# A change to a kernel

A Trainium2 kernel in raw Bass. Each change is traced through the code before it is run; then its result is given, and at the end why.

## The inputs

From the reference program:

~~~python
kernel_name = 'mk_xattn_seq_d2_seqx_r2_98df86'
~~~

The reference program's inputs, by name, type and shape:

~~~text
x: float32 [16, 256, 512]
ctx_1024: float32 [16, 256, 512]
mask_BxSxS2_bk0: bool [16, 256, 256]
L0_xattn_qn_w: float32 [512]
L0_xattn_qn_b: float32 [512]
L0_xattn_cn_w: float32 [512]
L0_xattn_cn_b: float32 [512]
L0_xattn_n2_w: float32 [512]
L0_xattn_n2_b: float32 [512]
L0_xattn_q_w: float32 [512, 512]
L0_xattn_kv_w: float32 [512, 1024]
L0_xattn_proj_w: float32 [512, 512]
L0_xattn_proj_b: float32 [512]
L0_xattn_fc1_w: float32 [512, 2048]
L0_xattn_fc1_b: float32 [2048]
L0_xattn_fc2_w: float32 [2048, 512]
L0_xattn_fc2_b: float32 [512]
L1_xattn_Wq1: float32 [16, 512, 32]
L1_xattn_Wk1: float32 [16, 512, 32]
L1_xattn_Wv1: float32 [16, 512, 32]
L1_xattn_Wq2: float32 [16, 512, 32]
L1_xattn_Wk2: float32 [16, 512, 32]
L1_xattn_Wv2: float32 [16, 512, 32]
L1_xattn_ln1_g: float32 [512]
L1_xattn_ln1_b: float32 [512]
L1_xattn_ln2_g: float32 [512]
L1_xattn_ln2_b: float32 [512]
L1_xattn_ln3_g: float32 [512]
L1_xattn_ln3_b: float32 [512]
L1_xattn_fc1_w: float32 [512, 512]
L1_xattn_fc1_b: float32 [512]
L1_xattn_fc2_w: float32 [512, 512]
L1_xattn_fc2_b: float32 [512]
~~~

## The kernel

This version passes the check below. Parts that the changes do not touch are left out, as marked.

~~~python
import math
from contextlib import ExitStack
import numpy as np
import concourse.bass as bass
from concourse import mybir
F32 = mybir.dt.float32
F32R = mybir.dt.float32r
BF16 = mybir.dt.bfloat16
I32 = mybir.dt.int32
U8 = mybir.dt.uint8
ALU = mybir.AluOpType
ACT = mybir.ActivationFunctionType
AX_X = mybir.AxisListType.X
P = 128
B, S, C = 16, 256, 512
# ... lines 16 to 19 left out
TT = S // P
# ... lines 21 to 32 left out
class Chain:
# ... lines 34 to 41 left out
    def done(self, ins):
        ins.then_inc(self.sem, 1)
        self.k += 1
# ... lines 45 to 83 left out
class Common:
    def __init__(self, nc):
# ... lines 86 to 92 left out
        self.keep = r("rows_that_count", [P, B * TT])
# ... lines 94 to 114 left out
def attention_phase(nc, kind, x_src, ctx_src, mask_src, dst, mats, vecs, common, last):
# ... lines 116 to 133 left out
    ident, keep = common.ident, common.keep
# ... lines 135 to 138 left out
    if masked_ctx:
        x_in = rest("x_in", [P, TT, C])
# ... lines 141 to 174 left out
    else:
# ... lines 176 to 178 left out
        x_in = rest("x_in", [P, TT, C])
# ... lines 180 to 214 left out
    if cross:
        m0 = r("m0", [P, TT])
# ... lines 217 to 240 left out
    where = dict(zip(
# ... lines 242 to 244 left out
        banks(nc, kind, {
            "mask": ("scores0", "scores1", "scores2", "scores3", "probsT", "attended", "work0", "work1"),
            "causal": ("scores0", "scores1", "work1", "attended", "scores2", "scores3", "work0", "probsT"),
            "cross": ("scores0", "scores1", "work0", "attended", "scores2", "scores3", "work1", "probsT")}[kind])))
# ... lines 249 to 286 left out
    def sync(sp):
        def load_rows(b, first=False):
# ... lines 289 to 295 left out
            if by_quads:
                for q in range(QUADS):
                    sp.dma_start(x_in[q * QUAD:(q + 1) * QUAD].rearrange("p t (a f) -> p (t a) f", f=P),
                                 quadrant_tokens(x_src, b, q)).then_inc(s["x_loaded"], IT)
            else:
                sp.dma_start(x_in[:], tokens(x_src, b)).then_inc(s["x_loaded"], IT)
# ... lines 302 to 312 left out
        def rows_to_see(b):
# ... lines 314 to 316 left out
            sp.dma_start(x_in[:], tokens(x_src, b)).then_inc(s["x_loaded"], IT)
# ... lines 318 to 327 left out
        def normed_by_quads(b):
            hold(sp, s["x_ready"], 4 * (b + 1), s)
            for to, t in zip(normed_at, (x_in, c_in)):
# ... lines 331 to 401 left out
        def turn(b, prev=True, nxt=True, after=True, late=True):
            ending = cross and not nxt
            if ending and b == B - 1:
                sp.wait_ge(s["t_ps"], NP * B)
                sp.wait_ge(s["x_seen"], B)
                sp.dma_start(x_in[:], tokens(x_src, B - 1)).then_inc(s["last_loaded"], IT)
# ... lines 408 to 438 left out
        yield from turn(0, prev=False, late=False)
# ... lines 440 to 447 left out
        yield from turn(B, nxt=False, after=False)
# ... lines 449 to 454 left out
    def gpsimd(pool):
# ... lines 456 to 483 left out
        def normalise(b):
# ... lines 485 to 487 left out
            for i in range(4):
                t = (x_in if i < 2 else c_in)[:, i % 2]
# ... lines 490 to 530 left out
            ins.then_inc(s["e0_in"], 1)
        def power(b, i):
            n = n_norms * (b - 1) + i + 1
            pool.wait_ge(s["lnvar"], n)
            pool.tensor_tensor(rstd[i][:], rstd[i][:], common.half[:, 0:TT], ALU.pow).then_inc(s["lnrstd"], 1)
            hold(pool, s["lnrstd"], n, s)
        def residual(b, res=res):
            hold(pool, s["post_ps"], 2 * b, s)
            for t in range(TT):
                pool.tensor_tensor(res[:, t], res[:, t], g_rep[:], ALU.mult).then_inc(s["res_gained"], 1)
            for t in range(TT):
                pool.wait_ge(s["res_gained"], TT * (b - 1) + t + 1)
                ins = pool.tensor_tensor(res[:, t], res[:, t], b_rep[:], ALU.add)
            ins.then_inc(s["res_shifted"], 1)
        def last_norm(b):
            i = n_norms - 1
            power(b, i)
            if causal:
                hold(pool, stored, IT * (b - 1) + 1, s)
            for t in range(TT):
                ins = pool.tensor_scalar(y[:, t], (y if cross else res)[:, t], minus_mean[i][:, t:t + 1],
                                         rstd[i][:, t:t + 1], ALU.add, ALU.mult)
                ins.then_inc(s["normed"], 1)
            pool.wait_ge(s["normed"], TT * b)
            if causal:
                pool.sem_inc(s["res_free"], 1)
        def last_gain(b):
            gain, shift = (g3, b3) if cross else (g_rep, b_rep)
            for t in range(TT):
                pool.tensor_tensor(y[:, t], y[:, t], gain[:], ALU.mult).then_inc(s["gained"], 1)
            for t in range(TT):
                pool.wait_ge(s["gained"], TT * (b - 1) + t + 1)
                ins = pool.tensor_tensor(y[:, t], y[:, t], shift[:], ALU.add)
            ins.then_inc(s["out_ready"], 1)
            pool.wait_ge(s["out_ready"], b)
        def turn(b, prev=True, cur=True, nxt=True):
            if masked_ctx:
                if nxt:
                    normalise(b + 1)
                elif cur:
                    yield ROOM
                if prev:
                    add_bias(b)
                if nxt:
                    gain(b + 1, 0)
                    gain(b + 1, 1)
                    gain(b + 1, 2)
                    turned_hi(b + 1, 0)
                    turned_hi(b + 1, 1)
                    gain(b + 1, 3)
                    turned_hi(b + 1, 2)
                    turned_hi(b + 1, 3)
                if not cur:
                    yield ROOM
                return
            if causal:
                if cur:
                    query0(b, 1)
                    query0(b, 2)
                    if not nxt:
                        yield ROOM
                else:
                    yield ROOM
                    yield ROOM
                if cur:
                    query0(b, 3)
                if nxt:
                    query0(b + 1, 0)
                if prev:
                    last_norm(b)
                if not nxt:
                    yield ROOM
                if prev:
                    last_gain(b)
                return
# ... lines 606 to 614 stand in the diff
                                       ).then_inc(s["tail_rstd"], 1)
                return
            if prev:
                query0(b, 2)
            if nxt and prev:
                masked_context(b + 1)
            if prev:
                power(b, 0)
            if prev:
                query0(b, 3)
                residual(b)
            if not prev:
                matrix_hi(3)
                matrix_hi(4)
            if nxt:
                query0(b + 1, 0)
                query0(b + 1, 1)
            if prev and nxt:
                last_norm(b)
                last_gain(b)
        if masked_ctx:
            half = common.half[:, 0:TT]
            pool.wait_ge(s["first_var"], 1)
            pool.tensor_tensor(rstd[:, 0:TT], rstd[:, 0:TT], half, ALU.pow).then_inc(s["first_rstd"], 1)
            pool.wait_ge(s["first_rstd"], 1)
            pool.tensor_tensor(first_bias[:], minus_mean[:, 0:TT], rstd[:, 0:TT], ALU.mult).then_inc(s["first_rstd"], 1)
            pool.wait_ge(s["var_ready"], 1)
            pool.tensor_tensor(rstd[:, TT:], rstd[:, TT:], half, ALU.pow).then_inc(s["rstd_ready"], 1)
            pool.wait_ge(s["rstd_ready"], 1)
            for t in range(TT):
                pool.tensor_scalar(c_in[:, t], c_in[:, t], minus_mean[:, TT + t:TT + t + 1],
                                   rstd[:, TT + t:TT + t + 1], ALU.add, ALU.mult).then_inc(s["x_ready"], 2)
            for k in range(NP):
                turned_hi(0, k)
            constants()
            yield OPENED
        if causal:
            yield OPENING
            query0(0, 0)
            yield OPENED
        if cross:
            masked_context(0)
            yield OPENING
            query0(0, 0)
            yield OPENING
            query0(0, 1)
            yield OPENING
            masked_context(1)
            query0(0, 2)
            yield OPENING
            query0(0, 3)
            yield OPENED
        if masked_ctx:
            pool.wait_ge(s["columns_ready"], 1)
            pool.wait_ge(s["bias_loaded"], IT)
        yield from turn(0, prev=False)
        if not masked_ctx:
            pool.wait_ge(s["vec_loaded"], IT * NV)
        with pool.Fori(1, B - 1) as b:
            yield from turn(b)
        if lengths:
            pool.wait_ge(common.s["past_causal" if cross else "past_mlp"], 4)
            last.clear()
        yield from turn(B - 1, nxt=False)
        yield from turn(B, cur=False, nxt=False)
        if cross:
            pool.wait_ge(common.s["past_cross"], 4)
            s.clear()
    def scalar(act):
        def matrix_hi(i, quarters=range(KC)):
            act.wait_ge(s[f"stage_loaded{i}"], IT)
            for k in quarters:
                act.activation(W[i][:, 0, k], raw[i][:, k], ACT.Copy, scale=-SCALE if i == 0 else 1.0
                               ).then_inc(s["w_hi_done"], 1)
        def turned(b, k):
# ... lines 690 to 737 left out
        def attended(b, c, n=1):
            act.wait_ge(s["av_done"], KC * b + c + n)
            act.wait_ge(s["nan_done"], KC * b + c + n)
            for i in range(n):
                at = S * ((c + i) % 2)
                act.activation(OT[(c + i) % 2][:], O[:, at:at + S], ACT.Identity,
                               bias=nan0[:, (c + i) % KC:(c + i) % KC + 1]).then_inc(s["ot_done"], 1)
# ... lines 745 to 838 left out
        def causal_turn(b, prev, cur, nxt):
# ... lines 840 to 850 left out
            if cur and prev:
                attended(b, -2, 2)
            elif prev:
                attended(b, -1)
            if cur:
# ... lines 856 to 901 left out
                attended(b, 0, 2)
# ... lines 903 to 912 left out
            if cur:
# ... lines 914 to 921 left out
                if not nxt:
                    attended(b, 2)
# ... lines 924 to 934 left out
        def cross_end(b):
            copy(b, -1)
            attended(b, -1)
# ... lines 938 to 940 left out
        def cross_turn(b, prev, cur, nxt):
# ... lines 942 to 946 left out
            if prev:
                attended(b, -2, 2)
# ... lines 949 to 997 left out
            if cur:
                copy(b, 9)
                attended(b, 0, 2)
# ... lines 1001 to 1008 left out
            if cur:
# ... lines 1010 to 1014 left out
                if not nxt:
                    attended(b, 2)
# ... lines 1017 to 1033 left out
        if masked_ctx:
            act.wait_ge(s["first_rstd"], 2)
            for t in range(TT):
                act.activation(x_in[:, t], x_in[:, t], ACT.Identity, scale=rstd[:, t:t + 1],
# ... lines 1038 to 1097 left out
    def vector(dve):
        head = {"mask": 6, "causal": 9, "cross": 13}[kind]
        per = {"mask": 4, "causal": 13, "cross": 19}[kind]
        chain = Chain(dve, s["chain"], head, per)
# ... lines 1102 to 1107 left out
        def turn_over(b, k):
# ... lines 1109 to 1139 left out
            dve.transpose(turned_rows(b, k).rearrange("p c (a j) -> p c a j", j=QUAD),
                          x_in[:].rearrange("p t (a i c) -> p c (t a) i", a=4, c=KC)[:, 2 * k:2 * k + 2]
                          ).then_inc(s["t_ps"], 1)
        def front(b):
            dve.wait_ge(s["x_loaded"], IT * (b + 1))
            if masked_ctx and isinstance(b, int) and b == 0:
                for i, sem in enumerate((s["first_var"], s["var_ready"])):
# ... lines 1147 to 1149 left out
                    for t in range(TT):
                        ins = dve.bn_stats(stats[:, TT * i + t, :], (c_in if i else x_in)[:, t])
# ... lines 1152 to 1159 left out
            elif masked_ctx:
                dve.wait_ge(s["c_loaded"], IT * (b + 1))
                for i in range(4):
                    ins = dve.bn_stats(stats[:, i, :], (x_in if i < 2 else c_in)[:, i % 2])
                chain.done(ins)
# ... lines 1165 to 1167 left out
                chain.done(ins)
# ... lines 1169 to 1171 left out
            else:
                chain.done(dve.tensor_reduce(big[:], x_in[:], AX_X, ALU.max, apply_absolute_value=True))
# ... lines 1174 to 1194 left out
        def cuts(b, c):
# ... lines 1196 to 1203 left out
            chain.done(dve.reciprocal(nan0[:, one], lens[:, one]))
# ... lines 1205 to 1231 left out
        def over_sums(b, p):
            dve.wait_ge(s["exp_done"], UNITS * b + 2 * HC * (p + 1))
            chain.done(dve.reciprocal(rs[:], sums[:, p]))
            chain.wait()
            dve.tensor_copy(rs32[:], rs[:].unsqueeze(3).to_broadcast([P, TT, 2 * HC, DH])).then_inc(s["rs_done"], 1)
        def normed(b, p):
# ... lines 1238 to 1241 left out
        def attended(b, c, n=1):
            dve.wait_ge(s["z_ps"], KC * b + c + n)
            c = c % KC
            some, at = slice(HC * (c % 2), HC * (c % 2 + n)), S * (c % 2)
            own = rs[:, :, some]
            chain.done(dve.reciprocal(own, sums[:, c // 2, :, some]))
            chain.wait()
            chain.done(dve.tensor_tensor(own, own, m_cur[:].unsqueeze(2).to_broadcast([P, TT, HC * n]), ALU.mult))
            chain.wait()
            dve.tensor_tensor(z[:, :, c * P:(c + n) * P].rearrange("p t (h d) -> p t h d", h=HC * n),
                              O[:, at:at + n * S].rearrange("p (t h d) -> p t h d", t=TT, h=HC * n),
                              own.unsqueeze(3).to_broadcast([P, TT, HC * n, DH]), ALU.mult).then_inc(s["z_done"], n)
        def ln_var(b, i):
            for t in range(TT):
                ins = dve.bn_aggr(mv[:, t, :], stats[:, t, :])
            chain.done(ins)
            chain.wait()
            dve.tensor_scalar(minus_mean[i][:], mv[:, :, 0], -1.0, None, ALU.mult)
            dve.tensor_scalar(rstd[i][:], mv[:, :, 1], EPS, None, ALU.add).then_inc(s["lnvar"], 1)
# ... lines 1261 to 1269 left out
        def shift_parts():
            dve.wait_ge(s["vec_loaded"], IT * NV)
            dve.wait_ge(s["stage_loaded3"], IT)
            chain.done(dve.tensor_scalar(shift[:], raw[3][:, 0], gb_col[:, 1, 0:1], None, ALU.mult))
            for k in range(1, KC):
# ... lines 1275 to 1277 left out
                if k < KC - 1:
                    chain.done(ins)
# ... lines 1280 to 1283 left out
        def add_z(b):
# ... lines 1285 to 1288 left out
            chain.done(ins)
        def row_stats():
# ... lines 1291 to 1293 left out
            chain.done(ins)
# ... lines 1295 to 1323 left out
        def fed(b, t):
            if t == 0:
                dve.wait_ge(stored, IT * (b - 1) + 1)
                dve.wait_ge(s["res_shifted"], b)
            dve.wait_ge(s["proj_ps"], TT * (b - 1) + t + 1)
            dve.tensor_tensor(y[:, t], W0[:], f2b[:], ALU.add).then_inc(s["proj_read"], 1)
            dve.wait_ge(s["proj_read"], TT * (b - 1) + t + 2)
            chain.done(dve.scalar_tensor_tensor(out=y[:, t], in0=y[:, t], scalar=m0[:, t:t + 1],
                                                in1=res[:, t], op0=ALU.mult, op1=ALU.add))
            chain.wait()
            chain.done(dve.bn_stats(stats[:, t, :], y[:, t]))
            if t == TT - 1:
                chain.hold(s)
                dve.sem_inc(s["res_free"], 1)
        def rows_kept(b):
            chain.done(dve.tensor_copy(m_cur[:], m_next[:]))
            if causal:
                chain.done(dve.tensor_copy(keep[:, bass.ds(b * TT, TT)], m_next[:]))
            chain.hold(s)
        def mask_turn(b, prev, cur, nxt, after=True):
# ... lines 1344 to 1351 left out
            if prev:
                normed(b, -1)
# ... lines 1354 to 1382 left out
            normed(b, 0)
# ... lines 1384 to 1412 left out
                dve.sem_inc(s["chain"], 2)
                chain.k += 2
        def causal_turn(b, prev, cur, nxt):
# ... lines 1416 to 1429 left out
            if cur and prev:
                attended(b, -2, 2)
            elif prev:
                attended(b, -1)
# ... lines 1434 to 1442 left out
            if not cur:
# ... lines 1444 to 1446 left out
                ln_var(b, 0)
# ... lines 1448 to 1473 left out
            if prev:
                row_stats()
                ln_var(b, 0)
            attended(b, 0, 2)
# ... lines 1478 to 1490 left out
            else:
                yield ROOM
                attended(b, 2)
# ... lines 1494 to 1500 left out
        def cross_turn(b, prev, cur, nxt, after):
# ... lines 1502 to 1508 left out
            if prev:
                attended(b, -2, 2)
            if cur and prev:
                rows_kept(b)
            if nxt and prev:
                rows_seen(b + 1)
            if prev:
                add_z(b)
            if cur and prev:
                minima(b, 1)
            if prev:
                row_stats()
                ln_var(b, 0)
            if cur:
                cuts(b, 2)
            if prev:
                normed_rows(b)
            if cur:
                qk_lo(b, 3)
            if nxt and not prev:
                turned(b + 1, 0)
                turned(b + 1, 1)
                shift_parts()
            if cur:
                minima(b, 2, (0, 1))
            if nxt and prev:
                turned(b + 1, 0)
            if prev:
                post_lo(b, 0)
                post_lo(b, 1)
            if cur:
                minima(b, 2, (2, 3))
            if nxt and prev:
                turned(b + 1, 1)
            if prev:
                chain.done(dve.tensor_copy(m0[:], keep[:, bass.ds((b - 1) * TT, TT)]))
                chain.wait()
            if nxt and not prev:
                turned(b + 1, 2)
                turned(b + 1, 3)
            if cur:
                cuts(b, 3)
            if nxt and prev:
                turn_over(b + 1, 2)
            if prev:
                hidden_parts(b, 0)
            if nxt and prev:
                turn_over(b + 1, 3)
            if nxt and prev:
                turned(b + 1, 2)
                turned(b + 1, 3)
            if cur:
                attended(b, 0, 2)
            if cur and prev:
                minima(b, 3, (0, 1))
            if prev:
                hidden_parts(b, 1)
            else:
                shift_through()
                matrix_lo(3)
            if cur:
                minima(b, 3, (2, 3) if prev else range(HC))
            if nxt and not prev:
                matrix_lo(4, (0, 1))
                qk_lo(b + 1, 0)
                matrix_lo(4, (2, 3))
            if nxt and after:
                turn_over(b + 2, 0)
                turn_over(b + 2, 1)
            if nxt and prev:
                qk_lo(b + 1, 0)
            if prev:
                fed(b, 0)
            if cur and not nxt:
                attended(b, 2)
# ... lines 1584 to 1592 stand in the diff
            if prev and nxt:
                ln_var(b, 1)
        def last_sums():
            dve.wait_ge(s["exp_done"], UNITS * B)
            own = rs[:, :, HC:]
            chain.done(dve.reciprocal(own, sums[:, 1, :, HC:]))
            chain.wait()
            chain.done(dve.tensor_tensor(own, own, m_cur[:].unsqueeze(2).to_broadcast([P, TT, HC]), ALU.mult))
            chain.wait()
        def last_rows(c0, c1):
            dve.wait_ge(s["last_loaded"], IT)
            dve.wait_ge(s["z_done"], KC * (B - 1) + c1 + 1)
            for t in range(TT):
                ins = dve.tensor_tensor(x_in[:, t, c0 * P:c1 * P], x_in[:, t, c0 * P:c1 * P], z[:, t, c0 * P:c1 * P],
                                        ALU.add)
            chain.done(ins)
            chain.wait()
            for t in range(TT):
                for c in range(c0, c1):
                    ins = dve.bn_stats(last_stats[:, t, c, :], x_in[:, t, c * P:(c + 1) * P])
# ... lines 1613 to 1619 stand in the diff
                              rs[:, :, HC:].unsqueeze(3).to_broadcast([P, TT, HC, DH]), ALU.mult
                              ).then_inc(s["z_done"], 1)
            last_rows(KC - 1, KC)
            for t in range(TT):
                ins = dve.bn_aggr(mv[:, t, :], last_stats[:, t].rearrange("p k s -> p (k s)"))
            chain.done(ins)
            chain.wait()
            chain.done(dve.tensor_scalar(minus_mean[0][:], mv[:, :, 0], -1.0, None, ALU.mult))
# ... lines 1628 to 1641 stand in the diff
                dve.tensor_copy(hT[0][:, m, :], h32[:, m, :]).then_inc(s["f1_hi"], 1)
                dve.wait_ge(s["f1_hi"], n)
# ... lines 1644 to 1649 stand in the diff
            chain.done(ins)
            chain.wait()
            for t in range(TT):
                dve.wait_ge(s["proj_ps"], TT * (b - 1) + t + 1)
                chain.done(dve.scalar_tensor_tensor(out=c_in[:, t], in0=SC[t][:], scalar=m0[:, t:t + 1],
                                                    in1=x_in[:, t], op0=ALU.mult, op1=ALU.add))
                chain.wait()
                chain.done(dve.bn_stats(stats[:, t, :], c_in[:, t]))
                chain.wait()
                chain.done(dve.bn_aggr(mv[:, t, :], stats[:, t, :]))
                chain.wait()
                dve.tensor_scalar(rstd[1][:, t:t + 1], mv[:, t, 1:2], EPS, None, ALU.add).then_inc(s["tail_var"], 1)
                chain.done(dve.scalar_tensor_tensor(out=c_in[:, t], in0=c_in[:, t], scalar=mv[:, t, 0:1],
                                                    in1=g3[:], op0=ALU.subtract, op1=ALU.mult))
            chain.wait()
            for t in range(TT):
                dve.wait_ge(s["tail_rstd"], t + 1)
                dve.scalar_tensor_tensor(out=c_in[:, t], in0=c_in[:, t], scalar=rstd[1][:, t:t + 1], in1=b3[:],
                                         op0=ALU.mult, op1=ALU.add).then_inc(s["tail_ready"], 1)
        def turn(b, prev=True, cur=True, nxt=True, after=True):
            if prev and cur:
                chain.turn(b)
            if cross and not cur:
                cross_end(b)
            elif cross:
                cross_turn(b, prev, cur, nxt, after)
            else:
                yield from mask_turn(b, prev, cur, nxt, after) if masked_ctx else causal_turn(b, prev, cur, nxt)
        dve.sem_inc(s["z_done"], 1)
        dve.sem_inc(s["proj_read"], 1)
        if masked_ctx:
            front(0)
            dve.wait_ge(s["columns_ps"], 1)
            dve.tensor_copy(wcol[:].rearrange("p v k -> p k v"),
                            PT[:, 0:4 * KC].rearrange("p (k v) -> p k v", k=KC)).then_inc(s["columns_ready"], 1)
            matrix_lo(0, (0, 1))
            turned(0, 0)
            turned(0, 1)
            matrix_lo(0, (2, 3))
            turned(0, 2)
            turned(0, 3)
            matrix_lo(1)
            matrix_lo(2)
            mask_floats(0)
            qk_lo(0, 0)
            minima(0, 0)
            front(1)
            qk_lo(0, 1)
            yield OPENED
        if causal:
            dve.wait_ge(last["y_seen"], 1)
            rows_seen(0)
            turn_over(0, 0)
            turn_over(0, 1)
            yield OPENING
            matrix_lo(0)
            yield OPENING
            turned(0, 0)
            turned(0, 1)
            yield OPENING
            matrix_lo(1)
            yield OPENING
            matrix_lo(2)
            yield OPENING
            qk_lo(0, 0)
            cuts(0, 0)
            qk_lo(0, 1)
            yield OPENED
            dve.wait_ge(s["tri_done"], 2)
        if cross:
            for i in range(3):
                for k in range(KC):
                    matrix_lo(i, (k,))
                    yield OPENING
# ... lines 1724 to 1754 left out
        yield from turn(0, prev=False)
# ... lines 1756 to 1765 left out
        yield from turn(B, cur=False, nxt=False)
        if cross:
            dve.sem_inc(common.s["past_cross"], 1)
    def tensor(pe):
        def turn_over(b, k):
            src = x_in if k < 2 else c_in
# ... lines 1772 to 1835 left out
        def turn_probs(b, u):
            n = UNITS * b + u + 1
            h = u % HC
            pe.wait_ge(s["exp_done"], n)
            if h == (2 if u >= 0 and shared(b) else 3):
                probs_free(b, u // HC)
            if h == 3 and (cross and u < 0 or shared(b)):
                pe.wait_ge(s["copied"], n - 1)
            at = 0
            for kt in range(TT):
                for qt in range(TT):
                    if kt * P < WIDTH[qt]:
                        ins = pe.transpose(probs_bank(b, u)[:, at:at + P], prob[:, u % 4, qt, kt * P:(kt + 1) * P],
                                           ident[:])
                        at += P
            ins.then_inc(s["pt_ready"], 1)
        def probs_free(b, c):
            turned_free(b, c)
            if lengths and not (isinstance(b, int) and KC * b + c + 1 >= KC * B):
                pe.wait_ge(s["len_ready"], KC * b + c + 2)
        def turned_free(b, c):
            if c > 0 or not isinstance(b, int) or b > 0:
                pe.wait_ge(s["copied"], UNITS * b + HC * c)
        def attend(b, c, n=1):
            pe.wait_ge(s["z_done"], KC * b + c + 1)
            for c in range(c, c + n):
                pe.wait_ge(s["copied"], UNITS * b + HC * (c + 1))
                if c == 0:
                    pe.wait_ge(s["v_ready"], 2 * b + 2)
                at = S * (c % 2)
                for kt in range(TT):
                    q0 = P if causal and kt else 0
                    for h in range(HC):
                        ins = pe.matmul(O[h * DH:(h + 1) * DH, at + q0:at + S], V[:, kt, HC * (c % KC) + h, :],
                                        probT[:, (HC * c + h) % 8, kt * S:kt * S + S - q0],
                                        start=(kt == 0), stop=(kt == 1))
                ins.then_inc(s["av_done"], 1)
        def attended(b, c, n=1):
            pe.wait_ge(s["ot_done"], KC * b + c + n)
            for i in range(n):
                for qt in range(TT):
                    at = S * (c % 2) + (n * qt + i) * P
                    ins = pe.transpose(O[:, at:at + P], OT[(c + i) % 2][:, qt * P:(qt + 1) * P], ident[:])
            ins.then_inc(s["z_ps"], n)
        def turn_sums(b, p):
            pe.wait_ge(s["rs_done"], 2 * b + p + 1)
            pe.wait_ge(s["ot_done"], 2 * b + p + 1)
            for i in range(2):
                for qt in range(TT):
                    ins = pe.transpose(O[:, i * S + qt * P:i * S + (qt + 1) * P],
                                       rs32[:, qt, HC * i:HC * (i + 1)].rearrange("p h d -> p (h d)"), ident[:])
            ins.then_inc(s["z_ps"], 1)
        def post_turn(b, p, res=res):
            src = res
            for i in range(2):
                for t in range(TT):
                    ch = 2 * p + i
                    ins = pe.transpose(POST_BANK[p][:, i * S + t * P:i * S + (t + 1) * P],
                                       src[:, t, ch * P:(ch + 1) * P], ident[:])
            ins.then_inc(s["post_ps"], 1)
        def project(b, t, half):
            ins = product(pe, project_bank(b, t)[:], lambda k, a: zT[a][:, k, t * P:(t + 1) * P],
                          lambda k, p: W[3][:, p, k, :], half)
            if half:
                ins.then_inc(s["proj_ps"], 1)
        def feed1(b, p, halves=(0, 1)):
            for i in halves:
                m = 2 * p + i
                if p == 0 and i == 0:
                    for half in range(2):
                        pe.wait_ge(s["post_lo"], 2 * (b - 1) + half + 1)
                        product(pe, W1[:, 0:S], lambda k, a: W[3][:, a, k, 0:P], lambda k, q: x2T[q][:, k, :], half)
                    continue
                ins = product(pe, (W0 if p else W1)[:, i * S:(i + 1) * S],
                              lambda k, a: W[3][:, a, k, m * P:(m + 1) * P], lambda k, q: x2T[q][:, k, :])
            if i == 1:
                ins.then_inc(s["f1_ps"], 1)
        def feed2(b, t):
# ... lines 1914 to 1922 stand in the diff
            pe.wait_ge(s["proj_read"], TT * (b - 1) + 1)
            for half in range(2):
                pe.wait_ge(s["post_hi"], 2 * (b - 1) + half + 1)
                for m in range(KC):
                    for k in (2 * half, 2 * half + 1):
                        for a in range(2):
                            pe.matmul(END_BANK[m][:, 0:S], W[3][:, a, k, m * P:(m + 1) * P], x2T[0][:, k, :],
                                      start=(k == 0 and a == 0), stop=False)
            pe.wait_ge(s["post_lo"], 2 * b)
            for m in range(KC):
                for k in range(KC):
                    ins = pe.matmul(END_BANK[m][:, 0:S], W[3][:, 0, k, m * P:(m + 1) * P], x2T[1][:, k, :],
                                    start=False, stop=(k == KC - 1))
                ins.then_inc(s["f1_ps"], 1)
            for t in range(TT):
                for k in range(KC):
                    if t == 0:
                        pe.wait_ge(s["f1_lo"], 2 * (b - 1) + k + 1)
                    for n, (a, p) in enumerate(PASSES):
                        ins = pe.matmul(SC[t][:], hT[a][:, k, t * P:(t + 1) * P], W[4][:, p, k, :],
                                        start=(k == 0 and n == 0), stop=(k == KC - 1 and n == len(PASSES) - 1))
                ins.then_inc(s["proj_ps"], 1)
        def shift_through():
            pe.wait_ge(s["shift_ready"], 1)
            for m in range(KC):
                ins = pe.matmul(W1[:, m:m + 1], shift[:, m * P:(m + 1) * P], ones[:, 0:1].bitcast(F32),
                                start=True, stop=True)
            ins.then_inc(s["bias_ps"], 1)
        def first_product(out, i, lhs, rhs, t_lo):
            for k in range(KC):
                pe.wait_ge(s["w_lo_done"], KC * i + k + 1)
                if k % 2 == 0:
                    pe.wait_ge(s["t_lo"], t_lo + k // 2 + 1)
                for n, (a, c) in enumerate(PASSES):
                    ins = pe.matmul(out, lhs(k, a), rhs(k, c), start=(k == 0 and n == 0),
                                    stop=(k == KC - 1 and n == len(PASSES) - 1))
            return ins
        def scores_taken(b, u):
            pe.wait_ge(s["exp_done"], UNITS * b + u + 1)
        def mask_end(b):
            attend(b, -2, 2)
            yield ROOM
            pe.wait_ge(s["post_lo"], 2 * b - 1)
            project(b, 0, 0)
            turn_sums(b, -1)
            project(b, 1, 0)
            pe.wait_ge(s["post_lo"], 2 * b)
            project(b, 0, 1)
            project(b, 1, 1)
        def mask_turn(b, prev, cur, nxt):
            if prev:
                scores(b, 0)
                attend(b, -2, 2)
                pe.wait_ge(s["qk_lo"], KC * b + 1)
                queries(b, 1)
                keys(b, 1)
            turn_probs(b, 0)
            turn_probs(b, 1)
            if prev:
                turn_sums(b, -1)
            turn_probs(b, 2)
            pe.wait_ge(s["v_ready"], 2 * b + 1)
            values(b, 1, None if prev else 0)
            turn_probs(b, 3)
            scores(b, 1)
            pe.wait_ge(s["qk_lo"], KC * b + 2)
            queries(b, 2)
            keys(b, 2)
            turn_probs(b, 4)
            turn_probs(b, 5)
            if prev:
                pe.wait_ge(s["post_lo"], 2 * b)
                pe.wait_ge(s["v_ready"], 2 * b + 2)
                project(b, 0, 0)
            turn_probs(b, 6)
# ... lines 1998 to 2008 left out
            attend(b, 0, 2)
# ... lines 2010 to 2054 left out
        def causal_turn(b, prev, cur, nxt):
# ... lines 2056 to 2061 left out
            if cur and prev:
                attend(b, -2, 2)
            if not cur:
                attend(b, -1)
                yield ROOM
                yield ROOM
                attended(b, -1)
# ... lines 2069 to 2075 left out
            if prev:
                attended(b, -2, 2)
# ... lines 2078 to 2105 left out
            attend(b, 0, 2)
# ... lines 2107 to 2121 left out
            attended(b, 0, 2)
# ... lines 2123 to 2129 left out
            if not nxt:
                attend(b, 2)
# ... lines 2132 to 2145 left out
            if not nxt:
                attended(b, 2)
# ... lines 2148 to 2151 left out
        def cross_turn(b, prev, cur, nxt):
            if prev:
                turn_probs(b, -1)
                scores(b, 0)
                attend(b, -2, 2)
# ... lines 2157 to 2165 left out
            if prev:
                attended(b, -2, 2)
# ... lines 2168 to 2188 left out
                turn_probs(b, 6)
            elif cur:
                turn_probs(b, 6)
                pe.wait_ge(s["v_ready"], 2 * b + 1)
                values(b, 1, 0)
            if cur and not prev:
                values(b, 1, 1)
                turn_probs(b, 7)
                pe.wait_ge(s["t_lo"], NP * (b + 1) + 2)
                scores(b, 2)
                pe.wait_ge(s["v_ready"], 2 * b + 2)
                turn_over(b + 1, 2)
                pe.wait_ge(s["qk_lo"], KC * (b + 1))
                turn_over(b + 1, 3)
            elif cur:
                turn_probs(b, 7)
                scores(b, 2)
            if prev:
                pe.wait_ge(s["res_done"], b)
                if cur:
                    pe.wait_ge(s["qk_lo"], KC * (b + 1))
                else:
                    pe.wait_ge(s["f1_lo"], 2 * (b - 1))
                post_turn(b - 1, 0)
                pe.wait_ge(s["z_done"], KC * b + 1)
                post_turn(b - 1, 1)
            if cur:
                energies0(b, 3)
                if prev:
                    values(b, 1, 1)
            if prev:
                feed1(b, 0, (0,))
            if cur:
                if not prev:
                    pe.wait_ge(last["z_done"], KC * B + 1)
                attend(b, 0, 2)
                turn_probs(b, 8)
            if prev:
                feed1(b, 0, (1,))
            if cur:
                turn_probs(b, 9)
            if cur:
                turn_probs(b, 10)
            pe.wait_ge(s["v_ready"], 2 * b + 2)
            if prev:
                feed1(b, 1, (0,))
                attended(b, 0, 2)
                feed1(b, 1, (1,))
            else:
                attended(b, 0, 2)
                pe.wait_ge(s["t_lo"], NP * (b + 2))
                shift_through()
            if cur:
                turn_probs(b, 11)
                scores(b, 3)
                if not nxt:
                    attend(b, 2)
            if nxt:
                if prev:
                    pe.wait_ge(s["f1_act"], 2 * (b - 1) + 1)
                    pe.wait_ge(s["t_lo"], NP * (b + 1) + 2)
                else:
                    pe.wait_ge(s["bias_done"], 1)
                queries(b + 1, 0)
                if prev:
                    pe.wait_ge(s["t_lo"], NP * (b + 2))
                keys(b + 1, 0)
            if cur:
                turn_probs(b, 12)
            if prev:
                pe.wait_ge(s["f1_lo"], 2 * b)
                feed2(b, 0)
            else:
                pe.wait_ge(s["bias_done"], 1)
            if cur:
# ... lines 2264 to 2269 stand in the diff
                energies0(b + 1, 0)
            if prev:
                pe.wait_ge(s["proj_read"], TT * (b - 1) + 2)
# ... lines 2273 to 2279 stand in the diff
            elif nxt:
                keys(b + 1, 1, 1)
        def turn(b, prev, cur, nxt):
            if cross and not cur:
                cross_end(b)
            elif cross:
                cross_turn(b, prev, cur, nxt)
            elif masked_ctx and not cur:
                yield from mask_end(b)
            else:
                yield from (mask_turn if masked_ctx else causal_turn)(b, prev, cur, nxt)
        def first_queries():
            first_product(QK_BANK[:, 0:S], 0, lambda k, a: W[0][:, a, k, 0:P], lambda k, p: xT[p][:, k, :], 0)
        def first_keys():
            first_product(QK_BANK[:, S:2 * S], 1, lambda k, a: W[1][:, a, k, 0:P], lambda k, p: cT[p][:, k, :],
                          NP - 2).then_inc(s["qk_ps"], 1)
        def first_values():
            pe.wait_ge(s["w_lo_done"], 3 * KC)
            values(0, 0, 0)
            values(0, 0, 1)
        if masked_ctx:
            pe.wait_ge(s["pool_setup"], 1)
            pe.wait_ge(s["vec_loaded"], IT * NV)
            for k in range(KC):
                for q in range(QUADS):
                    ins = pe.matmul(PT[q * QUAD:(q + 1) * QUAD, 4 * k:4 * k + 4],
                                    ident[:].rearrange("p (i k) -> p k i", k=KC)[:, k], wraw[:, :, q],
                                    start=True, stop=True)
            ins.then_inc(s["columns_ps"], 1)
            turn_over(0, 0)
            turn_over(0, 1)
            pe.wait_ge(s["t_act"], 1)
            turn_over(0, 2)
            pe.wait_ge(s["t_act"], 2)
            turn_over(0, 3)
            first_queries()
            first_keys()
            pe.wait_ge(s["w_lo_done"], 3 * KC)
            values(0, 0, 0)
            scores(0, 0)
            values(0, 0, 1)
            queries(0, 1)
            keys(0, 1)
            yield OPENED
        if causal:
            yield OPENING
            pe.wait_ge(last["gelu"], HID // P * MLP_TURNS)
            first_queries()
            first_keys()
            first_values()
            energies0(0, 0)
            pe.wait_ge(s["qk_lo"], 1)
            queries(0, 1)
            keys(0, 1)
            yield OPENED
        if cross:
            pe.wait_ge(last["v_ready"], 2 * B)
            turn_over(0, 0)
            yield OPENING
            pe.wait_ge(last["qk_lo"], KC * B)
            turn_over(0, 1)
            yield OPENING
            pe.wait_ge(s["t_lo"], 1)
            turn_over(0, 2)
            yield OPENING
            pe.wait_ge(s["t_lo"], 2)
            pe.wait_ge(s["w_lo_done"], KC)
            queries(0, 0)
            yield OPENING
            pe.wait_ge(s["t_lo"], 3)
            turn_over(0, 3)
            yield OPENING
            pe.wait_ge(s["t_lo"], 4)
            pe.wait_ge(s["w_lo_done"], 2 * KC)
            keys(0, 0)
# ... lines 2355 to 2394 left out
def mlp_phase(nc, x_src, dst, normed, w1, w2, n_w, n_b, b1, b2, common, last):
# ... lines 2396 to 2400 left out
    n_t = normed.rearrange("b s c -> (b s) c").rearrange("(n t p) c -> n p t c", t=NT, p=P)
    n_q = normed.rearrange("b s c -> (b s) c").rearrange("(n r) c -> n r c", r=N)
# ... lines 2403 to 2482 left out
    def gpsimd(pool):
# ... lines 2484 to 2486 left out
        def residual(b, first=False):
            if not first:
                pool.wait_ge(stored, IT * b)
                pool.wait_ge(s["y_seen"], b)
            for t in range(NT):
                pool.tensor_tensor(y[:, t], x[:, t], b2r[:], ALU.add).then_inc(s["x_biased"], 1)
# ... lines 2493 to 2496 left out
        residual(0, first=True)
        yield OPENED
        with pool.Fori(0, TURNS - 1) as b:
            power(b + 1)
            residual(b + 1)
# ... lines 2502 to 2757 left out
def two_layers(nc, a, out):
# ... lines 2759 to 2767 left out
    normed = nc.dram_tensor("normed_rows", [B, S, C], F32).ap()
    phases.append(mlp_phase(nc, x1, x2, normed, a["L0_xattn_fc1_w"], a["L0_xattn_fc2_w"], a["L0_xattn_n2_w"],
# ... lines 2770 to 2830 left out
~~~

## The check

Each version is built for the chip and then run in the instruction-level simulator with its race detector on. The run must end, and the outputs must be finite and agree with the reference within bounds. A version can fail by a data race, a semaphore race, a deadlock, NaN or inf, wrong values, a read of memory that it has not written, or a refusal by the build. The simulator fills memory that was never written with NaN and refuses most reads of bytes that still belong to an earlier tile. The race detector takes semaphore waits and drains, with what follows from them, as order. Queue order serves between TensorE's matmuls and transposes, except in the row-tile case below; on another engine it does not order a compute instruction's write after an earlier compute instruction's read, whatever the distance. It also counts as data races, when nothing orders them, two engines on one PSUM bank and 32-partition quadrant, reads included; two matmuls from different row tiles of one tiling mode into one bank and quadrant; and two Pool instructions in which different Q7 cores both read or both write the same 16 partitions, the cores being counted from each operand's start partition. A wait on an engine's compute instruction covers its earlier compute instructions. Most reads of SBUF or PSUM bytes last written under another tensor's name are refused, padding included.

## Change 1, to the kernel above

~~~diff
--- before.py
+++ after.py
@@ -606,9 +606,9 @@
             if not cur:
                 pool.wait_ge(s["end_var"], 1)
                 pool.tensor_tensor(rstd[0][:], rstd[0][:], common.half[:, 0:TT], ALU.pow).then_inc(s["end_rstd"], 1)
+                residual(b, x_in)
                 last_norm(b - 1)
                 last_gain(b - 1)
-                residual(b, x_in)
                 for t in range(TT):
                     pool.wait_ge(s["tail_var"], t + 1)
                     pool.tensor_tensor(rstd[1][:, t:t + 1], rstd[1][:, t:t + 1], common.half[:, 0:1], ALU.pow
@@ -1584,9 +1584,9 @@
             if nxt:
                 cuts(b + 1, 0)
             else:
+                last_sums()
                 last_rows(0, KC - 1)
-                last_sums()
-            if prev:
+            if prev and nxt:
                 fed(b, 1)
             if nxt:
                 qk_lo(b + 1, 1)
@@ -1613,7 +1613,6 @@
             chain.done(ins)
             chain.wait()
         def cross_end(b):
-            chain.done(dve.tensor_copy(m0[:], keep[:, (B - 1) * TT:B * TT]))
             dve.wait_ge(s["z_ps"], KC * B)
             dve.tensor_tensor(z[:, :, C - P:C].rearrange("p t (h d) -> p t h d", h=HC),
                               O[:, S:].rearrange("p (t h d) -> p t h d", t=TT, h=HC),
@@ -1628,14 +1627,16 @@
             dve.tensor_scalar(rstd[0][:], mv[:, :, 1], EPS, None, ALU.add).then_inc(s["end_var"], 1)
             chain.wait()
             dve.wait_ge(s["end_var"], 1)
-            ln_var(b - 1, 1)
             dve.wait_ge(s["end_rstd"], 1)
             for t in range(TT):
                 ins = dve.tensor_scalar(x_in[:, t], x_in[:, t], minus_mean[0][:, t:t + 1], rstd[0][:, t:t + 1],
                                         ALU.add, ALU.mult)
             ins.then_inc(s["res_done"], 1)
+            fed(b - 1, 1)
+            chain.done(dve.tensor_copy(m0[:], keep[:, (B - 1) * TT:B * TT]))
             post_lo(b, 0)
             post_lo(b, 1)
+            ln_var(b - 1, 1)
             for m in range(KC):
                 n = 2 * (b - 1) + m + 1
                 dve.wait_ge(s["f1_act"], n)
@@ -1644,6 +1645,7 @@
                 dve.tensor_tensor(hT[1][:, m, :], h32[:, m, :], hT[0][:, m, :].bitcast(F32), ALU.subtract
                                   ).then_inc(s["f1_lo"], 1)
             dve.wait_ge(s["res_shifted"], b)
+            dve.wait_ge(s["normed"], TT * (b - 1))
             for t in range(TT):
                 ins = dve.scalar_tensor_tensor(out=x_in[:, t], in0=f2b[:], scalar=m0[:, t:t + 1], in1=x_in[:, t],
                                                op0=ALU.mult, op1=ALU.add)
@@ -1914,9 +1916,6 @@
             product(pe, W0[:], lambda k, a: hT[a][:, k, t * P:(t + 1) * P],
                     lambda k, p: W[4][:, p, k, :]).then_inc(s["proj_ps"], 1)
         def cross_end(b):
-            turn_probs(b, -1)
-            attend(b, -1)
-            attended(b, -1)
             pe.wait_ge(s["res_done"], b)
             post_turn(b - 1, 0, x_in)
             post_turn(b - 1, 1, x_in)
@@ -2264,6 +2263,11 @@
                 if not nxt:
                     attended(b, 2)
                 turn_probs(b, 13)
+                if not nxt:
+                    turn_probs(b, 14)
+                    turn_probs(b, 15)
+                    attend(b, 3)
+                    attended(b, 3)
             if nxt:
                 pe.wait_ge(s["qk_lo"], KC * (b + 1) + 1)
                 queries(b + 1, 1)
@@ -2273,7 +2277,7 @@
                 feed2(b, 1)
             if nxt and not prev:
                 keys(b + 1, 1, 0)
-            if cur:
+            if nxt:
                 turn_probs(b, 14)
             if nxt and prev:
                 keys(b + 1, 1)
~~~

### Trace

1. The hunks in order.
 - Pool, last pass (`not cur`, b = B = 16): `residual(b, x_in)` moves ahead of `last_norm(b - 1)` and `last_gain(b - 1)`. Touches x_in, y, rstd[1]; res_gained, res_shifted, normed, out_ready.
 - DVE `cross_turn`: `last_sums()` goes before `last_rows(0, KC - 1)`; `fed(b, 1)` is skipped in the last turn. Touches rs, x_in, y, W0, proj_read, res_free.
 - DVE `cross_end`: the m0 copy leaves the head. `ln_var(b - 1, 1)` moves behind `post_lo`; `fed(b - 1, 1)` and then the m0 copy come after `res_done`.
 - DVE `cross_end`: a wait on normed at TT*(b-1) is added before the x_in update.
 - PE `cross_end`: the opening unit -1, `attend` and `attended` go.
 - PE `cross_turn`: without nxt, units 14 and 15, `attend(b, 3)` and `attended(b, 3)` come after unit 13.
 - PE `cross_turn`: the later unit 14 is kept only under `nxt`.

2. PE indices. Old: b=16, u=-1, c=-1. New: b=15, u=15, c=3, with KC=4, HC=4, UNITS=16. exp_done: 16*16-1+1 = 256 against 240+16 = 256. Prob slot: -1%4 = 3 and 15%4 = 3. probT slot: (-4+h)%8 = (12+h)%8 = 4+h. O column: S*(c%2) = S both ways. OT index 1 both ways. copied: 256 both ways; z_done: 64 both ways; ot_done: 64 both ways. `v_ready` is waited only at c = 0. Units 14 and 15 run once each, since the later call of unit 14 is now under `nxt` and the opening unit -1 of `cross_end` is gone. The indices agree.

3. Can unit 15 overwrite transposed data still being copied? Old u=-1 also met `pe.wait_ge(s["copied"], n - 1)`; u=15 meets it only if `shared(b)`. In either case `probs_free` reaches copied 240+12 = 252, at h=3 without sharing or at h=2 with it. That pattern fits an h=3 bank of its own when `shared(b)` is false. `probs_bank` and `shared` are left out, so this stays residual risk. No printed line puts units 14 and 15 in one bank without the wait.

4. Does PE deadlock in turn 15? `attend(b, 3)` needs z_done 64. z_done starts at 1; before turn 15 it is 61, `attended(b, 0, 2)` makes 63 and `attended(b, 2)` 64. DVE reaches the latter after `fed(b, 0)`, which needs `feed2(b, 0)`, printed earlier on PE. Next, copied 256 and ot_done 64 come from ACT's `cross_end`, `copy(b, -1)` and `attended(b, -1)`. ACT must leave `cross_turn(15)` while `feed2(b, 1)` is still unissued. The reader of W0 from `feed2` is DVE's `fed`, and no printed ACT line waits for proj_ps; the ACT tail is left out. nan_done comes from `cuts(b, 3)`, earlier on DVE. No printed cycle.

5. O bank: may PE write it while DVE reads O[:, 0:S] in `attended(b, 2)`? The z_done 64 wait comes from that read, so `attend(b, 3)` follows it. The ot_done wait separates ACT's read from the final transposes. `cross_end` on DVE waits z_ps KC*B = 64 before reading O[:, S:]. Closed.

6. `last_sums` first: it writes rs[:, :, HC:]. The earlier reader is `attended(b, 0, 2)`, which used columns 0 to 2*HC; later `chain.wait()` calls in `fed(b, 0)` and `attended(b, 2)` cover it. The nearest reader, the last multiply of `attended(b, 2)`, reads columns 0 to HC. The half-ranges interleave over t without sharing bytes. Its exp_done 256 needs `scores(b, 3)`, issued before PE's `attend(b, 2)`. `last_rows` then still waits last_loaded and z_done 60+3+1 = 64.

7. `fed(15, 1)` in `cross_end(16)`. proj_ps target: 2*14+1+1 = 30, given by `feed2(15, 1)` at the end of turn 15. proj_read before it: 1 + 2*14 + 1 = 30; its add makes 31, and `proj_read, TT*(b-1)+t+2` = 31. m0 still holds the row set in turn 15, since the new copy comes after. Its write follows the read by the `chain.wait()` in `fed`. PE's `pe.wait_ge(s["proj_read"], TT * (b - 1) + 1)` with b=16 is 31, so END_BANK matmuls follow the read of W0. Between res_done and that point PE runs `post_turn`. Is a POST_BANK the W0 bank? The definition is left out, but the waits on qk_lo before half 0 and z_done before half 1 point to the query and O banks; `feed1` then reuses W1 behind post_lo. No W0 conflict appears.

8. `ln_var(15, 1)`: stats[:, 0] and [:, 1] are complete and `chain.hold(s)` in `fed` covers them. mv's earlier readers are covered by `dve.wait_ge(s["end_var"], 1)`, attached to the later of the two. lnvar reaches 2*14+2 = 30, and Pool's `power(15, 1)` asks for 30. Its `chain.wait()` also covers the m0 copy before the tail reads m0.

9. Pool order: could `residual(16, x_in)` block? It needs post_ps 32, from PE after res_done. DVE raises res_done before `fed`, having waited end_rstd, which Pool has already issued. Then `last_norm(15)` needs lnvar 30. `ln_var` waits on post_lo work, which depends on PE and ACT and not on Pool's norm. No cycle.

10. Reuse of rstd[1]: earlier, res_shifted 16 implied that `last_norm` had read it. Now res_shifted comes first. The tail writes rstd[1][:, t], so the question is whether Pool may still be reading. `ins.then_inc(s["normed"], 1)` is inside the t loop, so normed is 30 after `last_norm(15)`; the new wait asks TT*15 = 30. This covers both reads, and through Pool's lnvar wait the DVE reads of mv. `last_gain` reads y, g3 and b3, none of which the tail writes. Pool's own pow on rstd[1] waits tail_var. The late y store waits out_ready, still raised.

11. res_free now rises later, in `cross_end`. The printed SP load for the ending waits t_ps and x_seen, not res_free. res itself keeps its rows until `fed(15, 1)`, as the final residual uses x_in.

12. Forecast: the riskiest new access is the tail's write of rstd[1] after Pool's norm, and `dve.wait_ge(s["normed"], TT * (b - 1))` closes it. What remains is the unprinted bank choice for unit 15 and ACT's unprinted tail. The printed lines support a pass.

Verdict before the run: it passes the check (chance of passing: 77 in 100).

### Result

The version passed the check. It also gave the right result on a Trainium2 chip.

## Why change 1 passed

A near version failed with a data race:

~~~text
RaceCondition: Single-core race (core 0)
WRITE(cross_rstd1_187) without proper synchronization with prior op READ(cross_rstd1_187) which is Pool instruction #941, but this WRITE is only synchronized with Pool instructions through #939.
[cut]
~~~

From that version to this one:

~~~diff
--- before.py
+++ after.py
@@ -1646,4 +1646,5 @@
                                   ).then_inc(s["f1_lo"], 1)
             dve.wait_ge(s["res_shifted"], b)
+            dve.wait_ge(s["normed"], TT * (b - 1))
             for t in range(TT):
                 ins = dve.scalar_tensor_tensor(out=x_in[:, t], in0=f2b[:], scalar=m0[:, t:t + 1], in1=x_in[:, t],
~~~

The easiest place to break is the reuse of `rstd[1]` in the last pass. With b = 16, Pool now runs `residual(b, x_in)` before `last_norm(b - 1)`. So `dve.wait_ge(s["res_shifted"], b)` no longer shows that the norm has read `rstd[1]`. DVE's tail then writes `rstd[1][:, t:t + 1]`.

The added `dve.wait_ge(s["normed"], TT * (b - 1))` asks for 2 * 15 = 30. `last_norm(15)` raises `normed` once per row tile and brings it to 30 only with its second `tensor_scalar`, so both reads come first.

The near version lacks exactly this line. Its message reports a write of `cross_rstd1_187` that no wait orders after Pool's read, instruction #941, the write being synchronized only through #939. The message names no writer; likely it is the tail's write, the read is in `last_norm(15)`, and #939 is at `residual`'s end. The rule is the check's: semaphore waits and drains, with what follows from them, give the order, and a wait on an engine's compute instruction covers its earlier compute instructions, not its later ones. Both runs are simulator runs; this version was also right on a chip, and no chip run of the near version is shown.

The trace in hindsight. The forecast was right. Step 10 decided it: the old order let res_shifted 16 cover the norm's read, and the new wait at 30 replaces that. The message shows the same exposed read.

Step 4 is false in "before turn 15 it is 61". One initial increment, two in turn 0 and four in each of turns 1 to 14 give 59; `attended(b, -2, 2)` inside turn 15 makes 61, then 63 and 64, so the target of 64 stands.

Steps 3, 4, 7 and 11 rested in part on left-out lines: `probs_bank` and `shared`, ACT's tail, `POST_BANK`, and other users of `res_free`. The pass settles those doubts for this run; the banks themselves stay unprinted.

To carry over. When a block is moved ahead of another on one engine, check each wait elsewhere that relied on the moved block's increment to cover the other block's reads. Require an order after the passed-over block's last read, such as a wait on its own last increment or on a later compute instruction of its engine, before its operand is rewritten.
